# RWKV-style time mixing with decayed state, then a rotated SwiGLU block

A Trainium2 kernel in raw Bass, and a series of changes to it. Each change is traced through the code, then its result is given.

The kernel processes 1024 tokens in `G` = 4 groups of 256: `turn(0, first=True)`, a device loop over the middle groups, and `turn(G - 1, last=True)`. Each engine has its own program, and turn `g` overlaps the time mixing of group `g` with the feed-forward work on the group before it. The eight PSUM banks are shared between stages through constants such as `MIX_BANK`, `WD_BANK` and `OUT_BANK`, and counting semaphores order each write of a bank against the previous read. The first turn also prepares the down weights: the tensor engine's `rotate_down` fills a bank, the vector engine's `scale_down` moves it to `wdown`, and `wd_high` on the scalar engine and `split_low` on GPSIMD split it into a high and a low part. Before the loop the tensor engine waits for all the split weights.

## The inputs

The reference program's inputs, by name, type and shape:

~~~text
L0_attn_hidden: float32 [1, 1024, 256]
L0_attn_time_maa_x: float32 [1, 1, 256]
L0_attn_time_maa_w: float32 [1, 1, 256]
L0_attn_time_maa_k: float32 [1, 1, 256]
L0_attn_time_maa_v: float32 [1, 1, 256]
L0_attn_time_maa_r: float32 [1, 1, 256]
L0_attn_time_maa_g: float32 [1, 1, 256]
L0_attn_time_maa_w1: float32 [256, 160]
L0_attn_time_maa_w2: float32 [5, 32, 256]
L0_attn_time_decay: float32 [1, 1, 256]
L0_attn_time_decay_w1: float32 [256, 64]
L0_attn_time_decay_w2: float32 [64, 256]
L0_attn_time_faaaa: float32 [4, 64]
L0_attn_W_r: float32 [256, 256]
L0_attn_W_k: float32 [256, 256]
L0_attn_W_v: float32 [256, 256]
L0_attn_W_g: float32 [256, 256]
L0_attn_W_o: float32 [256, 256]
L0_attn_ln_gamma: float32 [256]
L0_attn_ln_beta: float32 [256]
L0_ffn_SU_ug: float32 [256]
L0_ffn_SU_dp: float32 [1024]
L0_ffn_Wscale_ug: float32 [2048]
L0_ffn_Wscale_dp: float32 [256]
L0_ffn_W_up: float32 [1024, 256]
L0_ffn_W_gate: float32 [1024, 256]
L0_ffn_W_down: float32 [256, 1024]
~~~

## The kernel

This version passes the check below. Parts that the changes do not touch are left out, as marked.

~~~python
from contextlib import ExitStack
import concourse.bass as bass
from concourse import mybir
F32 = mybir.dt.float32
F32R = mybir.dt.float32r
U32 = mybir.dt.uint32
ACT = mybir.ActivationFunctionType
ALU = mybir.AluOpType
T = 1024
C = 256
P = 128
CH = C // P
HS = 64
HEADS = C // HS
TG = 256
G = T // TG
Q = 128
J = TG // Q
DMIX = 32
DDEC = 64
INTER = 1024
IT = INTER // P
LEVELS = [1, 2, 4, 8, 16, 32, 64]
HALF = Q // 2
FFN_SCALE = 64.0
GN_EPS = 1e-05 * 8.0 ** 2
LN_EPS = 1e-05
VEC = {}
# ... lines 29 to 34 left out
VCOLS = _at
CONST = {}
# ... lines 37 to 40 left out
CCOLS = _at
PART = {"w": 0, "k": 1, "v": 2, "r": 3, "g": 4}
MIXES = ["w", "k", "r", "v", "g"]
Z_BANK = 5
MIX_BANK = {"w": 6, "k": 1, "r": 0, "v": 7, "g": 5}
DEC1_BANK = 6
DEC2_BANK = 0
PROJ_BANK = {"k": 1, "r": 4, "v": 5, "g": 6}
LEVEL_BANK = [3, 4]
DIAG_BANK = 0
KT_BANK = 1
OUT_BANK = 2
STATE_BANK = [0, 4]
NT_BANK = 3
WO_BANK = 2
UG_BANK = [5, 6]
WD_BANK = [2, 7]
FFN_BANK = 7
DOWN_AT = [0, 2, 5]
HB = 4
LAST_BANK = [7, 2]
def wait_last(eng, sem, value):
    if not isinstance(value, int) or value > 0:
        eng.wait_ge(sem, value)
def build(nc, d):
    with ExitStack() as ctx:
        def sb(name, shape, dt=F32):
            return ctx.enter_context(nc.sbuf_tensor(name, shape, dt))
        def sem(name):
            return ctx.enter_context(nc.semaphore(name))
        def moment_tiles(name, n):
            return {k: sb(f"{name}_{k}", [P, n]) for k in ("sum", "diff", "m2", "sq", "mean", "var", "m2n")}
        bank = [ctx.enter_context(nc.psum_tensor(f"bank{i}", [P, 512], F32)) for i in range(8)]
        xT = sb("xT", [P, CH, TG + 1])
# ... lines 75 to 83 left out
        wgate = sb("wgate", [P, CH, INTER])
        wdownT = sb("wdownT", [P, IT, C])
        wdown = sb("wdown", [P, IT, C])
        wsrow = sb("wsrow", [P, C])
        const = sb("const", [P, CCOLS])
        had, had_neg, ident, heads, masks = (const[:, CONST[n][0]:CONST[n][1]] for n in CONST)
# ... lines 90 to 105 left out
        A = sb("A", [P, J * CH, 2, Q])
        kT = sb("kT", [P, J, CH, P])
        S = sb("S", [P, CH, P])
# ... lines 109 to 135 left out
        L = {n: sem(f"load_{n}") for n in ("vec", "w1", "w2", "dw", "W_k", "W_r", "W_v", "W_g", "W_o", "wup",
# ... lines 137 to 223 left out
        def flat(t):
            return t[:].rearrange("p c t -> p (c t)")
        def half(b, c):
            return bank[b][:, c * TG:(c + 1) * TG]
        def halves(b):
            return bank[b][:, :].rearrange("p (c t) -> p c t", c=2)
        block = ctx.enter_context(nc.Block())
        @block.sync
        def _(sp):
# ... lines 233 to 235 left out
            for n in "krvg":
                sp.dma_start(proj[n][:], d["W_" + n]).then_inc(L["W_" + n], 16)
            sp.dma_start(wdownT[:], d["wdown"]).then_inc(L["wdown"], 16)
            sp.dma_start(const[:], d["const"]).then_inc(L["const"], 16)
            def load_xT(g):
# ... lines 241 to 248 left out
            load_xT(1)
            sp.dma_start(wsrow[:], d["wsrow"].to_broadcast([P, C])).then_inc(L["wsrow"], 16)
            sp.dma_start(wup[:], d["wup"]).then_inc(L["wup"], 16)
            sp.dma_start(wgate[:], d["wgate"]).then_inc(L["wgate"], 16)
# ... lines 253 to 268 left out
        def _(pool):
# ... lines 270 to 279 left out
            def mix_add(g, i):
                pool.wait_ge(mixed_ready, 5 * g + i + 1)
                wait_last(pool, {"w": dec1_psum, "k": k_psum, "r": r_psum, "v": v_psum, "g": g_psum}[MIXES[i]], g)
                nc.gpsimd.tensor_tensor(xm[MIXES[i]][:], mixed[:, i % 2], now, ALU.add).then_inc(xm_ready, 1)
# ... lines 284 to 298 left out
            def rsqrt1(g):
                pool.wait_ge(var1_ready, g + 1)
                wait_last(pool, y_ready, g)
                nc.gpsimd.tensor_tensor(rs1[:], m1["var"][:], neghalf[:, 0:J], ALU.pow).then_inc(rs1_ready, 1)
            def rsqrt2(r):
                pool.wait_ge(var2_ready, r + 1)
                pool.wait_ge(out_ready, r)
                nc.gpsimd.tensor_tensor(rs2[:], m2["var"][:], neghalf[:, 0:J], ALU.pow).then_inc(rs2_ready, 1)
            def split_low(parts, w, high_ready, highs, done, lo=0, hi=None):
                pool.wait_ge(high_ready, highs)
                nc.gpsimd.tensor_tensor(parts[1][:, lo:hi], w[:, lo:hi], parts[0][:, lo:hi].bitcast(F32),
                                        ALU.subtract).then_inc(done, 1)
            def h_low(r, it):
                pool.wait_ge(hh_ready, IT * r + it + 1)
                if it == 0:
                    pool.wait_ge(dn_psum, r)
                nc.gpsimd.tensor_tensor(hs[1][:, it], h[:, it % HB], hs[0][:, it].bitcast(F32), ALU.subtract).then_inc(
                    hl_ready, 1)
            def turn(g, first=False, last=False):
                for n in range(7):
                    scale_k(g, n)
                    if first and 2 <= n <= 5:
                        mix_add(1, n - 2)
                    elif not first and n >= 2:
                        h_low(g, n - 2)
                if first:
                    split_low(wu, wup, whi_ready, 1, wu_lo_ready)
                    split_low(wd, wdown, wd_hi_ready, 1, wd_lo_ready, 0, 6)
                else:
                    h_low(g, 5)
                    h_low(g, 6)
                    if not last:
                        h_low(g, 7)
                group_rsqrt(g)
                if first:
                    mix_add(1, 4)
                    split_low(wg, wgate, whi_ready, 2, wg_lo_ready)
                    split_low(wd, wdown, wd_hi_ready, 2, wd_lo_ready, 6, IT)
                elif last:
                    h_low(g, 7)
                else:
                    for i in range(5):
                        if i == 4:
                            rsqrt2(g)
                        mix_add(g + 1, i)
                rsqrt1(g)
                if last:
                    rsqrt2(g)
            for i in range(5):
                mix_add(0, i)
            turn(0, first=True)
            with pool.Fori(1, G - 1) as g:
                turn(g)
            turn(G - 1, last=True)
            for it in range(IT):
                h_low(G, it)
            for j in range(J):
                rsqrt2(G + j)
        @block.scalar
        def _(act):
            act.dma_start(vec[:], d["vec"]).then_inc(L["vec"], 16)
            act.dma_start(w2[:], d["w2"]).then_inc(L["w2"], 16)
            act.dma_start(w2g[:], d["w2g"]).then_inc(L["w2"], 16)
            act.dma_start(dw2[:], d["dw2"]).then_inc(L["dw"], 16)
            def z(g):
                act.wait_ge(z_psum, g + 1)
                wait_last(act, mix_psum, 5 * g)
                nc.scalar.activation(zt[:], half(Z_BANK, 0), ACT.Tanh)
                nc.scalar.activation(ztg[:], bank[Z_BANK][0:DMIX, TG:2 * TG], ACT.Tanh).then_inc(z_tanh, 1)
            def decay_tanh(g):
                act.wait_ge(dec1_psum, g + 1)
                wait_last(act, dec2_psum, g)
                nc.scalar.activation(tdec[:], bank[DEC1_BANK][0:DDEC, 0:TG], ACT.Tanh).then_inc(dec1_tanh, 1)
            def k_out(g):
                act.wait_ge(k_psum, g + 1)
                wait_last(act, kT_psum, g)
                wait_last(act, k_scaled, 7 * g)
                nc.scalar.copy(kq[:], halves(PROJ_BANK["k"])).then_inc(k_ready, 1)
            def decay(g):
                act.wait_ge(dec2_psum, g + 1)
                wait_last(act, w_ready, g)
                for c in range(CH):
                    last = nc.scalar.activation(edec[:, c], half(DEC2_BANK, c), ACT.Exp, bias=vcol("decay", c))
                last.then_inc(exp_ready, 1)
                act.wait_ge(exp_ready, g + 1)
# ... lines 384 to 386 left out
            def r_out(g):
                act.wait_ge(r_psum, g + 1)
                wait_last(act, q_scaled, 7 * g)
                wait_last(act, o_psum, 2 * g)
                for e in range(2):
                    lo, hi = e * HS, (e + 1) * HS
                    last = nc.scalar.copy(rq[lo:hi, :, e], halves(PROJ_BANK["r"])[lo:hi])
                last.then_inc(r_ready, 1)
            def v_out(g):
                act.wait_ge(v_psum, g + 1)
                wait_last(act, st_psum, 2 * g)
                nc.scalar.copy(vs[:], halves(PROJ_BANK["v"])).then_inc(v_ready, 1)
            def g_out(g):
                act.wait_ge(g_psum, g + 1)
                wait_last(act, og_ready, g)
                nc.scalar.activation(gT[:], halves(PROJ_BANK["g"]), ACT.Silu).then_inc(g_ready, 1)
            def bonus_out(g):
                act.wait_ge(bonus_psum, g + 1)
                wait_last(act, diag_written, g)
                nc.scalar.copy(bonus[:], bank[DIAG_BANK][:, 0:J * CH * 2].rearrange("p (a e) -> p a e", e=2)).then_inc(
                    bonus_copied, 1)
            def kT_out(g):
                act.wait_ge(kT_psum, g + 1)
                wait_last(act, st_psum, 2 * g)
                nc.scalar.copy(kT[:], bank[KT_BANK][:].rearrange("p (j c n) -> p j c n", j=J, c=CH)).then_inc(kT_ready, 1)
            def affine(g):
                act.wait_ge(nT_psum, g + 1)
                wait_last(act, og_ready, g)
                for c in range(CH):
                    last = nc.scalar.activation(nT[:, c], half(NT_BANK, c), ACT.Identity, bias=vcol("beta", c),
                                                scale=vcol("gamma", c))
                last.then_inc(nT_ready, 1)
            def y_signed(r):
                act.wait_ge(yT_psum, r + 1)
                act.wait_ge(yu_ready, r)
                nc.scalar.activation(ya[:], half(FFN_BANK, 0), ACT.Copy, scale=vcol("su_ug", 0)).then_inc(ya_ready, 1)
            def x_rotated(r):
                act.wait_ge(xh_psum, r + 1)
                act.wait_ge(ug_psum, IT * r)
                s = 1.0 / (C ** 0.5 * FFN_SCALE)
                nc.scalar.mul(xh[0][:, 0], half(FFN_BANK, 0), s)
                nc.scalar.mul(xh[0][:, 1], half(FFN_BANK, 1), -s).then_inc(xh_ready, 1)
            def silu(r, it):
                act.wait_ge(ug_psum, IT * r + it + 1)
# ... lines 431 to 433 left out
            def split_high(name, parts, w):
                act.wait_ge(L[name], 16)
                nc.scalar.copy(parts[0][:], w[:]).then_inc(whi_ready, 1)
            def wd_high(pairs, lo, hi):
                act.wait_ge(wd_ready, pairs)
                nc.scalar.copy(wd[0][:, lo:hi], wdown[:, lo:hi]).then_inc(wd_hi_ready, 1)
            def h_high(r, it):
                act.wait_ge(h_ready, IT * r + it + 1)
# ... lines 442 to 444 left out
            def silus(r, first=0, end=IT):
                for it in range(first, end):
                    silu(r, it)
                    if it > first:
                        h_high(r, it - 1)
                h_high(r, end - 1)
            def turn(g, first=False, last=False):
                if first:
                    bonus_out(0)
                    z(1)
                    split_high("wup", wu, wup)
                    split_high("wgate", wg, wgate)
                else:
                    x_rotated(g)
                    bonus_out(g)
                    silus(g, 0, 5 if last else IT)
                    if last:
                        silus(g, 5, 6)
                kT_out(g)
                if first:
                    decay_tanh(1)
                    wd_high(3, 0, 6)
                    k_out(1)
                    wd_high(4, 6, IT)
                    affine(0)
                    decay(1)
                    r_out(1)
                    v_out(1)
                    g_out(1)
                    y_signed(1)
                elif last:
                    silus(g, 6, 7)
                    silus(g, 7, IT)
                    affine(g)
                    y_signed(g + 1)
                else:
                    z(g + 1)
                    affine(g)
                    decay_tanh(g + 1)
                    k_out(g + 1)
                    decay(g + 1)
                    r_out(g + 1)
                    v_out(g + 1)
                    y_signed(g + 1)
                    g_out(g + 1)
            act.wait_ge(zeroed, 1)
# ... lines 491 to 508 left out
        def _(dve):
            def token_mix(g):
# ... lines 511 to 517 left out
                last.then_inc(xxx_ready, 1)
            def mix(g, i):
                dve.wait_ge(mix_psum, 5 * g + i + 1)
                wait_last(dve, xm_ready, 5 * g + max(i - 1, 0))
                for c in range(CH):
                    last = nc.vector.scalar_tensor_tensor(mixed[:, i % 2, c], half(MIX_BANK[MIXES[i]], c),
                                                          vcol("maa_" + MIXES[i], c), xx[:, c], ALU.add, ALU.mult)
                last.then_inc(mixed_ready, 1)
# ... lines 526 to 533 left out
            def diagonal(g):
# ... lines 535 to 537 left out
                nc.vector.tensor_tensor(A[:].rearrange("p a e t -> p (a e) t"),
                                        ident.rearrange("p (a t) -> p a t", a=1).to_broadcast([P, n, Q]),
                                        bonus[:].rearrange("p a (e t) -> p (a e) t", t=1).to_broadcast([P, n, Q]),
                                        ALU.mult).then_inc(diag_written, 1)
            def level(g, n, between=None):
                Ln = LEVELS[n]
                nb = TG // (2 * Ln)
                dve.wait_ge(level_psum, 7 * g + n + 1)
                if n == 0:
                    dve.wait_ge(w_ready, g + 1)
                else:
                    dve.wait_ge(wprod, 7 * g + n)
                    dve.wait_ge(q_scaled, 7 * g + n)
                w4 = wdec[n][:].rearrange("p c (b e) -> p c b e", e=2)
                for e in range(2):
                    lo, hi = e * HS, (e + 1) * HS
                    qq = rq[lo:hi, :, e].rearrange("p c (b e l) -> p c b e l", e=2, l=Ln)[:, :, :, 1]
                    last = nc.vector.tensor_tensor(qq, qq, w4[lo:hi, :, :, 0:1].to_broadcast([HS, CH, nb, Ln]), ALU.mult)
                last.then_inc(q_scaled, 1)
                if n == 0:
                    diagonal(g)
                    dve.wait_ge(diag_written, g + 1)
                else:
                    dve.wait_ge(A_copied, 7 * g + n)
                nc.vector.tensor_tensor(wdec[n + 1][:], w4[:, :, :, 0], w4[:, :, :, 1], ALU.mult).then_inc(wprod, 1)
                if between is not None:
                    between()
                m0 = HALF * n
                nbq = Q // (2 * Ln)
                m = J * CH * 2
                nc.vector.copy_predicated(
                    A[:].rearrange("p a e (b h l) -> p (a e) b h l", h=2, l=Ln)[:, :, :, 1],
                    masks[:, m0:m0 + HALF].bitcast(U32).rearrange("p (a b l) -> p a b l", a=1, l=Ln).to_broadcast(
                        [P, m, nbq, Ln]),
                    bank[LEVEL_BANK[n % 2]][:].rearrange("p (a b l) -> p a b l", a=m, l=Ln)).then_inc(A_copied, 1)
            def state(g, j):
                dve.wait_ge(st_psum, 2 * g + j + 1)
# ... lines 575 to 584 left out
            def moments(g, stat, m, n, eps, parts_done, var_ready):
# ... lines 586 to 593 left out
                nc.vector.tensor_tensor(m["var"][:], m["sq"][:], m["m2n"][:], ALU.add).then_inc(var_ready, 1)
                nc.vector.tensor_scalar(m["mean"][:], m["sum"][:], 0.5, None, ALU.mult).then_inc(parts_done, 1)
            heads_out = bank[OUT_BANK][:].rearrange("p (a n) -> p a n", n=HS)
            def per_head(t):
# ... lines 598 to 622 left out
            def residual1(g):
                dve.wait_ge(wo_psum, g + 1)
                wait_last(dve, y_ready, g)
                dve.wait_ge(xtok_loaded, 16 * g + 16)
                nc.vector.tensor_tensor(res[:], halves(WO_BANK), xtok[:], ALU.add).then_inc(res_ready, 1)
                dve.wait_ge(res_ready, g)
                moments1(g, res[:])
            def moments1(g, a):
                dve.wait_ge(wo_psum, g + 1)
                for j in range(J):
                    last = nc.vector.bn_stats(stat1[:, j], a[:, j])
                last.then_inc(stat1_done, 1)
                dve.wait_ge(stat1_done, g + 1)
                moments(g, stat1, m1, C, LN_EPS, mv1_done, var1_ready)
            def norm1(g, a):
# ... lines 638 to 644 left out
                last.then_inc(y_ready, 1)
            def rotate_down(s):
                a, o = ((wdownT, wdown), (wdown, wdownT))[s]
                if s == 0:
                    dve.wait_ge(L["wdown"], 16)
                else:
                    dve.wait_ge(wd_step, 1)
                a, o = (t[:].rearrange("p (b e l) c -> p b e (l c)", e=2, l=2 - s) for t in (a, o))
                nc.vector.tensor_tensor(o[:, :, 0], a[:, :, 0], a[:, :, 1], ALU.add)
                nc.vector.tensor_tensor(o[:, :, 1], a[:, :, 0], a[:, :, 1], ALU.subtract).then_inc(wd_step, 1)
            def scale_down(i):
                if i == 0:
                    dve.wait_ge(L["wsrow"], 16)
                    dve.wait_ge(wd_step, 2)
                dve.wait_ge(wd_psum, i + 1)
                for e in range(2):
                    it = 2 * i + e
                    last = nc.vector.scalar_tensor_tensor(wdown[:, it], half(WD_BANK[i // 3], e), sdu[:, it:it + 1], wsrow[:],
                                                          ALU.mult, ALU.mult)
                last.then_inc(wd_ready, 1)
            def y_butterfly(r):
                dve.wait_ge(ya_ready, r + 1)
                dve.wait_ge(xh_psum, r)
                nc.vector.scalar_tensor_tensor(yu[:, 0], half(FFN_BANK, 1), vcol("su_ug", 1), ya[:], ALU.mult, ALU.add)
                nc.vector.scalar_tensor_tensor(yu[:, 1], half(FFN_BANK, 1), vcol("su_ug", 1), ya[:], ALU.mult,
                                               ALU.subtract).then_inc(yu_ready, 1)
            def x_low(r):
                dve.wait_ge(xh_ready, r + 1)
                dve.wait_ge(ug_psum, IT * r)
                s = 1.0 / (C ** 0.5 * FFN_SCALE)
                for c in range(CH):
                    last = nc.vector.scalar_tensor_tensor(xh[1][:, c], half(FFN_BANK, c), -s if c else s,
                                                          xh[0][:, c].bitcast(F32), ALU.mult, ALU.subtract)
                last.then_inc(xl_ready, 1)
            def swiglu(r, it):
                dve.wait_ge(silu_ready, IT * r + it + 1)
                dve.wait_ge(hl_ready, IT * r + it + 1 - HB)
                nc.vector.scalar_tensor_tensor(h[:, it % HB], half(UG_BANK[it % 2], 0), wsu[:, it:it + 1], sg[:, it % 2],
                                               ALU.mult, ALU.mult).then_inc(h_ready, 1)
            def residual2(r):
                dve.wait_ge(dn_psum, r + 1)
                dve.wait_ge(out_ready, r)
                dve.wait_ge(y_ready, r)
                nc.vector.tensor_tensor(res2[:], halves(FFN_BANK), y[:], ALU.add).then_inc(res2_ready, 1)
# ... lines 689 to 692 left out
                last.then_inc(stat2_done, 1)
                dve.wait_ge(stat2_done, r)
                moments(r - 1, stat2, m2, C, LN_EPS, mv2_done, var2_ready)
            def norm2(r, a, j0=0, j1=J):
                dve.wait_ge(rs2_ready, r + 1)
                dve.wait_ge(mv2_done, 3 * r)
                dve.wait_ge(stored, 16 * min(r, G) if isinstance(r, int) else 16 * r)
                for j in range(j0, j1):
                    last = nc.vector.tensor_scalar(outs[:, j], a[:, j], m2["mean"][:, j:j + 1], rs2[:, j:j + 1],
                                                   ALU.subtract, ALU.mult)
                last.then_inc(out_ready, 1)
            def turn(g, first=False, last=False):
                if not first:
                    x_low(g)
                for n in range(7):
                    level(g, n, (lambda: swiglu(g, n - 1)) if not first and 1 <= n <= 5 else None)
                    if first:
                        if 1 <= n <= 4:
                            mix(1, n - 1)
                        if n in DOWN_AT:
                            scale_down(DOWN_AT.index(n))
                if not first:
                    swiglu(g, 5)
                if not first and not last:
                    swiglu(g, 6)
                    swiglu(g, 7)
                state(g, 0)
                if first:
                    scale_down(3)
                elif last:
                    swiglu(g, 6)
                else:
                    token_mix(g + 1)
                group_norm(g)
                if last:
                    swiglu(g, 7)
                else:
                    state(g, 1)
                    if not first:
                        mix(g + 1, 0)
                group_norm_apply(g)
                if first:
                    mix(1, 4)
                    gate(0)
                elif last:
                    gate(g)
                else:
                    mix(g + 1, 1)
                    residual2(g)
                    mix(g + 1, 2)
                    gate(g)
                    mix(g + 1, 3)
                    moments2(g, res2, res2_ready)
                    mix(g + 1, 4)
                    norm2(g, res2)
                if first or last:
                    moments1(g, halves(WO_BANK))
                    if last:
                        residual2(g)
                    norm1(g, halves(WO_BANK))
                else:
                    residual1(g)
                    norm1(g, res[:])
                if not last:
                    r_u_k(g + 1)
                y_butterfly(g + 1)
            dve.wait_ge(L["vec"], 16)
            nc.vector.tensor_scalar(wsu[:], vec[:, VEC["ws_up"]:VEC["ws_up"] + 2 * IT], FFN_SCALE, None, ALU.mult)
            nc.vector.tensor_scalar(sdu[:], vec[:, VEC["su_dp"]:VEC["su_dp"] + IT],
                                    1.0 / INTER ** 0.5, None, ALU.mult).then_inc(scales_ready, 1)
            dve.wait_ge(scales_ready, 1)
            dve.wait_ge(zeroed, 1)
            token_mix(0)
            for i in range(5):
                mix(0, i)
            rotate_down(0)
            rotate_down(1)
            r_u_k(0)
            token_mix(1)
# ... lines 772 to 778 left out
            for it in range(IT):
                swiglu(G, it)
                if it == 1:
                    norm2(G - 1, res2)
            for j in range(J):
                moments2(G + j, halves(LAST_BANK[j]), dn_psum, j, j + 1)
                norm2(G + j, halves(LAST_BANK[j]), j, j + 1)
        @block.tensor
        def _(pe):
            def loaded(name, count=16):
                pe.wait_ge(L[name], count)
            def keep_warm(n):
                for _ in range(n):
                    nc.tensor.matmul(bank[LEVEL_BANK[0]][:, 0:TG], xm["w"][:, 0, 0:P], xm["w"][:, 0], start=True, stop=True)
            def z(g):
                pe.wait_ge(xxx_ready, g + 1)
                if isinstance(g, int) and g == 1:
                    pe.wait_ge(v_ready, 1)
                elif not isinstance(g, int):
                    pe.wait_ge(h_ready, IT * g)
                for c in range(CH):
                    nc.tensor.matmul(half(Z_BANK, 0), w1[:, c, 0:P], xxx[:, c], start=c == 0, stop=c == CH - 1)
                for c in range(CH):
                    last = nc.tensor.matmul(bank[Z_BANK][0:DMIX, TG:2 * TG], w1[:, c, P:P + DMIX], xxx[:, c],
                                            start=c == 0, stop=c == CH - 1)
                last.then_inc(z_psum, 1)
            def mix(g, i, early=False):
                n = MIXES[i]
                f = PART[n]
                if i == 0:
                    pe.wait_ge(z_tanh, g + 1)
                    if early:
                        pe.wait_ge(g_ready, 1)
                elif n == "k" and not early:
                    wait_last(pe, kT_ready, g)
                elif n == "r":
                    if early:
                        pe.wait_ge(bonus_copied, 1)
                    else:
                        wait_last(pe, S_ready, 2 * g)
                elif n == "v":
                    wait_last(pe, res2_ready, g)
                lo, hi = (0, DMIX) if n == "g" else (f * DMIX, (f + 1) * DMIX)
                for c in range(CH):
                    w, zz = (w2g, ztg) if n == "g" else (w2, zt)
                    last = nc.tensor.matmul(half(MIX_BANK[n], c), w[lo:hi, c * P:(c + 1) * P], zz[lo:hi, :], start=True,
                                            stop=True, tile_position=(lo, 0))
                last.then_inc(mix_psum, 1)
            def dec1(g):
                pe.wait_ge(xm_ready, 5 * g + 1)
                for c in range(CH):
                    last = nc.tensor.matmul(bank[DEC1_BANK][0:DDEC, 0:TG], dw1[:, c], xm["w"][:, c], start=c == 0,
                                            stop=c == CH - 1)
                last.then_inc(dec1_psum, 1)
            def dec2(g):
                pe.wait_ge(dec1_tanh, g + 1)
                pe.wait_ge(mixed_ready, 5 * g + 3)
                for c in range(CH):
                    last = nc.tensor.matmul(half(DEC2_BANK, c), dw2[:, c * P:(c + 1) * P], tdec[:], start=True, stop=True)
                last.then_inc(dec2_psum, 1)
            def channels(g, n, done):
                i = MIXES.index(n)
                pe.wait_ge(xm_ready, 5 * g + i + 1)
                if n == "r":
                    wait_last(pe, S_ready, 2 * g)
                for a in range(CH):
                    for c in range(CH):
                        last = nc.tensor.matmul(half(PROJ_BANK[n], a), proj[n][:, c, a * P:(a + 1) * P], xm[n][:, c],
                                                start=c == 0, stop=c == CH - 1)
                last.then_inc(done, 1)
            def v(g):
                pe.wait_ge(xm_ready, 5 * g + 4)
                pe.wait_ge(mixed_ready, 5 * g + 5)
                for j in range(J):
                    for c in range(CH):
                        last = nc.tensor.matmul(half(PROJ_BANK["v"], j), xm["v"][:, c, j * Q:(j + 1) * Q],
                                                proj["v"][:, c], start=c == 0, stop=c == CH - 1)
                last.then_inc(v_psum, 1)
            def diagonal(g):
                pe.wait_ge(ruk_ready, g + 1)
                pe.wait_ge(w_ready, g + 1)
                for a in range(J * CH):
                    j, c = divmod(a, CH)
                    last = nc.tensor.matmul(bank[DIAG_BANK][:, 2 * a:2 * a + 2], ruk[:, c, j * Q:(j + 1) * Q], heads,
                                            start=True, stop=True)
                last.then_inc(bonus_psum, 1)
            def level(g, n):
                Ln = LEVELS[n]
                if n == 0:
                    pe.wait_ge(k_ready, g + 1)
                    pe.wait_ge(r_ready, g + 1)
                    wait_last(pe, nT_ready, g)
                elif n == 1:
                    pe.wait_ge(q_scaled, 7 * g + 1)
                    pe.wait_ge(k_scaled, 7 * g + 1)
                    pe.wait_ge(ruk_ready, g + 1)
                else:
                    pe.wait_ge(q_scaled, 7 * g + n)
                    pe.wait_ge(k_scaled, 7 * g + n)
                    pe.wait_ge(A_copied, 7 * g + n - 1)
                for a in range(J * CH):
                    j, c = divmod(a, CH)
                    qq = rq[:, c, :, j * Q:(j + 1) * Q].rearrange("p e (b h l) -> p e b h l", h=2, l=Ln)[:, :, :, 1]
                    last = nc.tensor.matmul(
                        bank[LEVEL_BANK[n % 2]][:, a * Q:(a + 1) * Q].rearrange("p (e b l) -> p e b l", e=2, l=Ln),
                        kq[:, c, j * Q:(j + 1) * Q], qq, start=True, stop=True)
                last.then_inc(level_psum, 1)
            def k_transpose(g, first):
                pe.wait_ge(k_scaled, 7 * g + 7)
                if first:
                    pe.wait_ge(mixed_ready, 5 + 2)
                for a in range(J * CH):
                    j, c = divmod(a, CH)
                    last = nc.tensor.transpose(bank[KT_BANK][:, a * P:(a + 1) * P], kq[:, c, j * Q:(j + 1) * Q], ident)
                last.then_inc(kT_psum, 1)
            def chunk(g, j, first):
                if j == 0:
                    if first:
                        pe.wait_ge(wd_ready, 3)
                    pe.wait_ge(A_copied, 7 * g + 7)
                    pe.wait_ge(q_scaled, 7 * g + 7)
                    pe.wait_ge(v_ready, g + 1)
                    wait_last(pe, y_ready, g)
                wait_last(pe, S_ready, 2 * g + j)
                for c in range(CH):
                    at = j * C + c * P
                    for e in range(2):
                        nc.tensor.matmul(bank[OUT_BANK][:, at + e * HS:at + (e + 1) * HS], rq[:, c, e, j * Q:(j + 1) * Q],
                                         S[:, c, e * HS:(e + 1) * HS], start=True, stop=False)
                        last = nc.tensor.matmul(bank[OUT_BANK][:, at + e * HS:at + (e + 1) * HS], A[:, j * CH + c, e],
                                                vs[:, j, c * P + e * HS:c * P + (e + 1) * HS], start=False, stop=True)
                last.then_inc(o_psum, 1)
                if j == 0:
                    pe.wait_ge(kT_ready, g + 1)
                    pe.wait_ge(bonus_copied, g + 1)
                    if first:
                        pe.wait_ge(mixed_ready, 5 + 3)
                for c in range(CH):
                    last = nc.tensor.matmul(bank[STATE_BANK[j]][:, c * P:(c + 1) * P], kT[:, j, c],
                                            vs[:, j, c * P:(c + 1) * P], start=True, stop=True)
                last.then_inc(st_psum, 1)
            def norm_transpose(g):
                pe.wait_ge(norm_ready, g + 1)
                for c in range(CH):
                    for j in range(J):
                        last = nc.tensor.transpose(bank[NT_BANK][:, c * TG + j * Q:c * TG + (j + 1) * Q],
                                                   norm[:, j, c * P:(c + 1) * P], ident)
                last.then_inc(nT_psum, 1)
            def w_o(g, add_x=False):
                if add_x:
                    pe.wait_ge(norm_ready, g + 1)
                    pe.wait_ge(xtok_loaded, 16 * g + 16)
                    nc.tensor.matmul(bank[WO_BANK][:], ident, flat(xtok), start=True, stop=False)
                pe.wait_ge(og_ready, g + 1)
                for j in range(J):
                    for c in range(CH):
                        last = nc.tensor.matmul(half(WO_BANK, j), og[:, c, j * Q:(j + 1) * Q], proj["o"][:, c],
                                                start=c == 0 and not add_x,
                                                stop=c == CH - 1 and (j == J - 1 or not add_x))
                last.then_inc(wo_psum, 1)
            def rotate_down(i):
                if i == 0:
                    pe.wait_ge(wd_step, 2)
                else:
                    pe.wait_ge(wd_ready, i)
                if i == 3:
                    pe.wait_ge(mixed_ready, 5 + 4)
                for e, m in enumerate((had, had_neg if i >= 2 else had)):
                    t = 4 * e + 2 * (i % 2)
                    last = nc.tensor.matmul(bank[WD_BANK[i // 3]][:], m, wdownT[:, t:t + 2].rearrange("p a c -> p (a c)"),
                                            start=e == 0, stop=e == 1)
                last.then_inc(wd_psum, 1)
            def y_transpose(r, first=False, last=False):
                pe.wait_ge(y_ready, r)
                if first:
                    pe.wait_ge(wd_ready, IT // 2)
                elif not last:
                    pe.wait_ge(mixed_ready, 5 * r + 4)
                pe.wait_ge(res2_ready, r)
                for c in range(CH):
                    for j in range(J):
                        last = nc.tensor.transpose(bank[FFN_BANK][:, c * TG + j * Q:c * TG + (j + 1) * Q],
                                                   y[:, j, c * P:(c + 1) * P], ident)
                last.then_inc(yT_psum, 1)
            def rotate_x(r):
                pe.wait_ge(yu_ready, r + 1)
                nc.tensor.matmul(bank[FFN_BANK][:], had, yu[:].rearrange("p c t -> p (c t)"), start=True,
                                 stop=True).then_inc(xh_psum, 1)
            def up_gate(r, it):
                if it == 0:
                    pe.wait_ge(xl_ready, r + 1)
                if it <= 1 and (not isinstance(r, int) or r < G):
                    pe.wait_ge((v_ready, g_ready)[it], r + 1)
                pe.wait_ge(h_ready, IT * r + max(it - 1, 0))
                b = UG_BANK[it % 2]
                for e, w in enumerate((wu, wg)):
                    terms = [(c, wp, xp) for c in range(CH) for wp, xp in ((1, 0), (0, 1), (0, 0))]
                    for n, (c, wp, xp) in enumerate(terms):
                        last = nc.tensor.matmul(half(b, e), w[wp][:, c, it * P:(it + 1) * P], xh[xp][:, c], start=n == 0,
                                                stop=n == len(terms) - 1)
                last.then_inc(ug_psum, 1)
            def down(r, j, first=0, end=IT, b=FFN_BANK, add_y=False):
                if add_y:
                    nc.tensor.matmul(half(b, j), ident, y[:, j], start=True, stop=False)
                for it in range(first, end):
                    if j == 0:
                        pe.wait_ge(hl_ready, IT * r + it + 1)
                    for hp, wp in ((1, 0), (0, 1), (0, 0)):
                        last = nc.tensor.matmul(half(b, j), hs[hp][:, it, j * Q:(j + 1) * Q], wd[wp][:, it],
                                                start=it == 0 and hp == 1 and not add_y,
                                                stop=it == IT - 1 and hp == wp == 0)
                if end == IT and (j == J - 1 or add_y):
                    last.then_inc(dn_psum, 1)
            def turn(g, first=False, last=False):
                if not first:
                    rotate_x(g)
                diagonal(g)
                for n in range(7):
                    level(g, n)
                    if first:
                        if n == 0:
                            z(1)
                        elif n <= 4:
                            mix(1, n - 1, early=True)
                        elif n == 6:
                            dec1(1)
                        if n in DOWN_AT:
                            rotate_down(DOWN_AT.index(n))
                    elif not last or n <= 4:
                        up_gate(g, n)
                    elif n == 6:
                        up_gate(g, 5)
                if not first and not last:
                    up_gate(g, 7)
                k_transpose(g, first)
                chunk(g, 0, first)
                if first:
                    rotate_down(3)
                    chunk(0, 1, first)
                    channels(1, "k", k_psum)
                    dec2(1)
                    mix(1, 4, early=True)
                    norm_transpose(0)
                    channels(1, "r", r_psum)
                    loaded("W_o")
                    w_o(0, add_x=True)
                    v(1)
                    channels(1, "g", g_psum)
                    keep_warm(2)
                    y_transpose(1, first=True)
                    keep_warm(3)
                elif last:
                    up_gate(g, 6)
                    chunk(g, 1, first)
                    up_gate(g, 7)
                    down(g, 0, 0, 7)
                    norm_transpose(g)
                    down(g, 0, 7)
                    down(g, 1, 0, 3)
                    w_o(g, add_x=True)
                    down(g, 1, 3)
                    keep_warm(4)
                    y_transpose(G, last=True)
                    keep_warm(3)
                else:
                    down(g, 0)
                    chunk(g, 1, first)
                    z(g + 1)
                    down(g, 1, 0, 3)
                    mix(g + 1, 0)
                    down(g, 1, 3, 5)
                    mix(g + 1, 1)
                    down(g, 1, 5)
                    norm_transpose(g)
                    for i in range(2, 5):
                        mix(g + 1, i)
                    dec1(g + 1)
                    channels(g + 1, "k", k_psum)
                    w_o(g)
                    dec2(g + 1)
                    channels(g + 1, "r", r_psum)
                    v(g + 1)
                    y_transpose(g + 1)
                    channels(g + 1, "g", g_psum)
            pe.wait_ge(warm_operand, 1)
            keep_warm(5)
            loaded("w1")
            z(0)
            keep_warm(2)
            loaded("w2", 32)
            for i in range(5):
                mix(0, i)
            loaded("dw", 32)
            dec1(0)
            loaded("W_k")
            channels(0, "k", k_psum)
            dec2(0)
            loaded("W_r")
            channels(0, "r", r_psum)
            loaded("W_v")
            v(0)
            loaded("W_g")
            channels(0, "g", g_psum)
            loaded("const")
            turn(0, first=True)
            pe.wait_ge(wu_lo_ready, 1)
            pe.wait_ge(wg_lo_ready, 1)
            pe.wait_ge(wd_lo_ready, 2)
            with pe.Fori(1, G - 1) as g:
                turn(g)
            turn(G - 1, last=True)
            rotate_x(G)
            keep_warm(3)
            for it in range(IT):
                up_gate(G, it)
            for j in range(J):
                down(G, j, b=LAST_BANK[j], add_y=True)
def _masks(np):
    s = np.arange(Q)[:, None]
    parts = []
    for n in LEVELS:
        t = np.arange(Q)
        t = t[(t // n) % 2 == 1][None, :]
        parts.append((s // (2 * n) == t // (2 * n)) & ((s // n) % 2 == 0))
    return np.concatenate(parts, axis=1).astype(np.float32)
# ... lines 1104 to 1108 left out
def kernel(**inputs):
# ... lines 1110 to 1114 left out
    A_, F_ = "L0_attn_", "L0_ffn_"
    def rows(m):
        return m.reshape(-1, P, m.shape[1]).transpose(1, 0, 2)
    def cols(v):
        return v.reshape(-1, P).T
# ... lines 1120 to 1138 left out
    d = {k: nc.dram_tensor(f"{k}_dram", v.shape, _mybir.dt.from_np(v.dtype), kind="ExternalInput").ap()
         for k, v in arrays.items()}
    out = nc.dram_tensor("out_dram", (1, T, C), F32, kind="ExternalOutput").ap()
# ... lines 1142 to 1146 left out
~~~

## The check

Each version is built for the chip and then run in the instruction-level simulator with its race detector on. The run must end, and the outputs must be finite and agree with the reference within bounds. A version can fail by a data race (a PSUM bank conflict among them), a semaphore race, a deadlock, NaN or inf, wrong values, a read of memory that it has not written, or a refusal by the build. The simulator fills memory that was never written with NaN and refuses most reads of bytes that still belong to an earlier tile.

## Change 1, to the kernel above

~~~diff
--- before.py
+++ after.py
@@ -56,7 +56,7 @@
 UG_BANK = [5, 6]
 WD_BANK = [2, 7]
 FFN_BANK = 7
-DOWN_AT = [0, 2, 5]
+DOWN_AT = [0, 2]
 HB = 4
 LAST_BANK = [7, 2]
 def wait_last(eng, sem, value):
@@ -333,7 +333,6 @@
                 if first:
                     mix_add(1, 4)
                     split_low(wg, wgate, whi_ready, 2, wg_lo_ready)
-                    split_low(wd, wdown, wd_hi_ready, 2, wd_lo_ready, 6, IT)
                 elif last:
                     h_low(g, 7)
                 else:
@@ -342,6 +341,8 @@
                             rsqrt2(g)
                         mix_add(g + 1, i)
                 rsqrt1(g)
+                if first:
+                    split_low(wd, wdown, wd_hi_ready, 2, wd_lo_ready, 6, IT)
                 if last:
                     rsqrt2(g)
             for i in range(5):
@@ -465,13 +466,13 @@
                     decay_tanh(1)
                     wd_high(3, 0, 6)
                     k_out(1)
-                    wd_high(4, 6, IT)
                     affine(0)
                     decay(1)
                     r_out(1)
                     v_out(1)
                     g_out(1)
                     y_signed(1)
+                    wd_high(4, 6, IT)
                 elif last:
                     silus(g, 6, 7)
                     silus(g, 7, IT)
@@ -659,7 +660,7 @@
                 dve.wait_ge(wd_psum, i + 1)
                 for e in range(2):
                     it = 2 * i + e
-                    last = nc.vector.scalar_tensor_tensor(wdown[:, it], half(WD_BANK[i // 3], e), sdu[:, it:it + 1], wsrow[:],
+                    last = nc.vector.scalar_tensor_tensor(wdown[:, it], half(WD_BANK[i // 2], e), sdu[:, it:it + 1], wsrow[:],
                                                           ALU.mult, ALU.mult)
                 last.then_inc(wd_ready, 1)
             def y_butterfly(r):
@@ -705,20 +706,20 @@
                 if not first:
                     x_low(g)
                 for n in range(7):
-                    level(g, n, (lambda: swiglu(g, n - 1)) if not first and 1 <= n <= 5 else None)
+                    level(g, n, (lambda: swiglu(g, n - 1)) if not first and 1 <= n <= (5 if last else 6) else None)
                     if first:
                         if 1 <= n <= 4:
                             mix(1, n - 1)
                         if n in DOWN_AT:
                             scale_down(DOWN_AT.index(n))
-                if not first:
+                if last:
                     swiglu(g, 5)
-                if not first and not last:
+                elif not first:
                     swiglu(g, 6)
                     swiglu(g, 7)
                 state(g, 0)
                 if first:
-                    scale_down(3)
+                    scale_down(2)
                 elif last:
                     swiglu(g, 6)
                 else:
@@ -749,6 +750,8 @@
                     moments1(g, halves(WO_BANK))
                     if last:
                         residual2(g)
+                    else:
+                        scale_down(3)
                     norm1(g, halves(WO_BANK))
                 else:
                     residual1(g)
@@ -894,7 +897,7 @@
             def chunk(g, j, first):
                 if j == 0:
                     if first:
-                        pe.wait_ge(wd_ready, 3)
+                        pe.wait_ge(wd_ready, 2)
                     pe.wait_ge(A_copied, 7 * g + 7)
                     pe.wait_ge(q_scaled, 7 * g + 7)
                     pe.wait_ge(v_ready, g + 1)
@@ -941,11 +944,11 @@
                     pe.wait_ge(wd_step, 2)
                 else:
                     pe.wait_ge(wd_ready, i)
-                if i == 3:
+                if i == 2:
                     pe.wait_ge(mixed_ready, 5 + 4)
                 for e, m in enumerate((had, had_neg if i >= 2 else had)):
                     t = 4 * e + 2 * (i % 2)
-                    last = nc.tensor.matmul(bank[WD_BANK[i // 3]][:], m, wdownT[:, t:t + 2].rearrange("p a c -> p (a c)"),
+                    last = nc.tensor.matmul(bank[WD_BANK[i // 2]][:], m, wdownT[:, t:t + 2].rearrange("p a c -> p (a c)"),
                                             start=e == 0, stop=e == 1)
                 last.then_inc(wd_psum, 1)
             def y_transpose(r, first=False, last=False):
@@ -1013,7 +1016,7 @@
                 k_transpose(g, first)
                 chunk(g, 0, first)
                 if first:
-                    rotate_down(3)
+                    rotate_down(2)
                     chunk(0, 1, first)
                     channels(1, "k", k_psum)
                     dec2(1)
@@ -1024,7 +1027,7 @@
                     w_o(0, add_x=True)
                     v(1)
                     channels(1, "g", g_psum)
-                    keep_warm(2)
+                    rotate_down(3)
                     y_transpose(1, first=True)
                     keep_warm(3)
                 elif last:
~~~

The change splits the four `rotate_down`/`scale_down` steps evenly over banks 2 and 7, runs the last pair later in the first turn with its `wd_high` and `split_low`, and moves one `swiglu` into level 6. Two things are to be checked: whether every use of bank 7 up to `y_transpose(1)` waits for the previous reader, and whether the waits on `wd_ready`, `wd_hi_ready` and `y_ready` form no cycle.

With `i // 2`, steps 2 and 3 use bank 7. In the first turn `mix(1, 3, early=True)` writes it first, behind the wait of `v(0)` for `mixed_ready` 5; the vector engine's `mix(1, 3)` reads it and brings `mixed_ready` to 9, for which `rotate_down(2)` waits. `rotate_down(3)` waits for `wd_ready` 3, raised by `scale_down(2)`, and `y_transpose(1, first=True)` waits for `IT // 2` = 4, raised by `scale_down(3)`. Every write of bank 7 follows the previous read. Bank 2 keeps steps 0 and 1, which the `wd_ready` wait of 2 in `chunk` covers.

`scale_down(2)`, now behind `state(0, 0)`, needs `rotate_down(2)`, issued after `chunk(0, 0)`; its `wd_ready` 3 releases `wd_high(3, 0, 6)`, which stands behind `kT_out(0)`, and through it the first `wd` split, which precedes `group_rsqrt(0)`. The vector engine runs `moments1`, `scale_down(3)`, then `norm1`. `scale_down(3)` needs `rotate_down(3)`, issued after `channels(1, "g", g_psum)`, whose input depends on `mix(1, 4)`, already done before `moments1`. From there `y_ready` 1 releases `y_transpose(1)`, then `y_signed(1)`, then `wd_high(4, 6, IT)`, which raises `wd_hi_ready` to 2 for the moved `split_low`. `rsqrt1(0)` now precedes that `split_low` and waits for `var1_ready`, raised inside `moments1`. The chain runs one way.

In the middle turns `swiglu(g, 5)` in level 6 needs `up_gate(g, 5)`, issued before `level(g, 6)`; the last turn issues it after `level(g, 6)` and keeps `swiglu(g, 5)` behind the levels.

Verdict: it passes the check.

Result: the version passed the check.

## Change 2, to the kernel above

~~~diff
--- before.py
+++ after.py
@@ -1066,10 +1066,12 @@
             z(0)
             keep_warm(2)
             loaded("w2", 32)
-            for i in range(5):
+            for i in range(3):
                 mix(0, i)
             loaded("dw", 32)
             dec1(0)
+            mix(0, 3)
+            mix(0, 4)
             loaded("W_k")
             channels(0, "k", k_psum)
             dec2(0)
~~~

The change issues `dec1(0)`, with its wait for the `dw` loads, between `mix(0, 2)` and `mix(0, 3)` on the tensor engine, where it used to follow all five mixes. Two things are to be checked: whether the `xm_ready` wait in `dec1(0)` can be met before `mix(0, 3)` is issued, and whether `dec1(0)` writes bank 6 only after the `w` mix there has been read.

`dec1(0)` waits for `xm_ready` 1. That count comes from `mix_add(0, 0)`, which waits for `mixed_ready` 1; its `wait_last` on `dec1_psum` has value 0 and emits no wait. `mixed_ready` 1 comes from the vector engine's `mix(0, 0)`, which waits for `mix_psum` 1, and its `wait_last` on `xm_ready` is also 0. `mix_psum` 1 is raised by the tensor engine's `mix(0, 0)`, which still stands ahead of `dec1(0)`. `mix(0, 3)` and `mix(0, 4)` raise counts 4 and 5, which nothing in this chain needs, so the wait is met and both mixes are then issued.

Bank 6 is `MIX_BANK["w"]` and also `DEC1_BANK`. The vector engine reads its halves 0 and 1 in `mix(0, 0)`, and `last.then_inc(mixed_ready, 1)` sits on the second read. `xm_ready` 1 lies behind that increment, so `dec1(0)` writes after both reads. The two later mixes write banks 7 and 5, neither of them bank 6, and `dec2(0)` keeps its own waits for `dec1_tanh` 1 and `mixed_ready` 3.

Verdict: it passes the check.

Result: the version passed the check.

## Change 3, to the kernel above

~~~diff
--- before.py
+++ after.py
@@ -894,7 +894,7 @@
             def chunk(g, j, first):
                 if j == 0:
                     if first:
-                        pe.wait_ge(wd_ready, 3)
+                        pe.wait_ge(wd_ready, 2)
                     pe.wait_ge(A_copied, 7 * g + 7)
                     pe.wait_ge(q_scaled, 7 * g + 7)
                     pe.wait_ge(v_ready, g + 1)
@@ -941,7 +941,7 @@
                     pe.wait_ge(wd_step, 2)
                 else:
                     pe.wait_ge(wd_ready, i)
-                if i == 3:
+                if i == 2:
                     pe.wait_ge(mixed_ready, 5 + 4)
                 for e, m in enumerate((had, had_neg if i >= 2 else had)):
                     t = 4 * e + 2 * (i % 2)
~~~

The change lowers the `wd_ready` wait in the first `chunk` from 3 to 2 and moves the `mixed_ready` wait in `rotate_down` from step 3 to step 2. Two things are to be checked: whether `chunk(0, 0)` writes bank 2 only after `scale_down(2)` has read it, and whether `rotate_down(3)` writes bank 7 only after the vector engine has read the `v` mix there.

`WD_BANK[i // 3]` puts steps 0 to 2 in bank 2, which is also `OUT_BANK`. `scale_down(2)` reads step 2 and raises `wd_ready` to 3, one above the new wait of 2. The next line of `chunk`, `pe.wait_ge(A_copied, 7 * g + 7)`, asks for 7, and the seventh increment is on the `copy_predicated` of `level(0, 6)`. With `DOWN_AT = [0, 2, 5]` the vector engine issues `scale_down(2)` after `level(0, 5)` and before `level(0, 6)`. The Trainium skill's PSUM page calls VectorE's queue strict FIFO, so `A_copied` 7 lies behind the reads of `scale_down(2)`, and `chunk(0, 0)` writes bank 2 after them.

Step 3 uses bank 7, where `mix(1, 3)` on the vector engine reads the `v` mix and brings `mixed_ready` to 9. `rotate_down(2)` now waits for 9 and precedes `rotate_down(3)` in the tensor engine's program. `rotate_down(3)` also waits for `wd_ready` 3, raised after that read.

The earlier wait cannot block: both engines have their `mix(1, 3)` at level 4, and `rotate_down(2)` stands at level 5.

Verdict: it passes the check.

Result: the version passed the check.

## Change 4, on top of change 1

~~~diff
--- before.py
+++ after.py
@@ -1069,10 +1069,12 @@
             z(0)
             keep_warm(2)
             loaded("w2", 32)
-            for i in range(5):
+            for i in range(3):
                 mix(0, i)
             loaded("dw", 32)
             dec1(0)
+            mix(0, 3)
+            mix(0, 4)
             loaded("W_k")
             channels(0, "k", k_psum)
             dec2(0)
~~~

The change moves `dec1(0)` and its `dw` load wait ahead of `mix(0, 3)` and `mix(0, 4)` in the tensor engine's opening sequence. Two things are to be checked: whether bank 6 has been read by the vector engine's `mix(0, 0)` before `dec1(0)` writes it, and whether `mix_add(0, 0)` can raise `xm_ready` without either of the two mixes now issued later.

Bank 6 is written by the tensor engine's `mix(0, 0)` and read in two halves by the vector engine's `mix(0, 0)`, whose second read raises `mixed_ready` to 1. GPSIMD's `mix_add(0, 0)` starts on that count and raises `xm_ready` to 1, and `dec1(0)` opens with `pe.wait_ge(xm_ready, 5 * g + 1)`, which is 1 for group 0. Its matmuls into `DEC1_BANK` therefore follow both reads.

`mix_add(0, 0)` needs `mixed_ready` 1 and, with `g` = 0, no count of `dec1_psum`. The vector engine's `mix(0, 0)` needs `mix_psum` 1, raised by the first of the three mixes that remain in `for i in range(3):`. The later mixes give `mix_psum` 4 and 5; `mix(0, 3)` and `mix(0, 4)` on the vector engine ask for those, both behind `mix(0, 0)` there, and the scalar engine's `z(1)` asks for 5 in the first turn. `xm_ready` rises without them.

Between `mix(0, 2)` and `dec1(0)` stands only `loaded("dw", 32)`, which reads no tile. `mix(0, 3)` still writes bank 7 before `turn(0, first=True)`, and `v(0)` still waits for `mixed_ready` 5 ahead of that turn's uses of it.

Verdict: it passes the check.

Result: the version passed the check.

## Change 5, to the kernel above

~~~diff
--- before.py
+++ after.py
@@ -333,7 +333,6 @@
                 if first:
                     mix_add(1, 4)
                     split_low(wg, wgate, whi_ready, 2, wg_lo_ready)
-                    split_low(wd, wdown, wd_hi_ready, 2, wd_lo_ready, 6, IT)
                 elif last:
                     h_low(g, 7)
                 else:
@@ -342,6 +341,8 @@
                             rsqrt2(g)
                         mix_add(g + 1, i)
                 rsqrt1(g)
+                if first:
+                    split_low(wd, wdown, wd_hi_ready, 2, wd_lo_ready, 6, IT)
                 if last:
                     rsqrt2(g)
             for i in range(5):
~~~

The change moves the second `split_low` of `wd`, for tiles 6 to `IT`, from before `rsqrt1(0)` to after it in the first turn on GPSIMD. Two things are to be checked: whether `var1_ready` can reach 1 for `rsqrt1(0)` without that `split_low` having run, and whether every `down` reads `wd[1][:, 6:IT]` only after `wd_lo_ready` has reached 2.

`var1_ready` is raised in `moments`, called from `moments1`, which starts on `wo_psum` 1 from `w_o(0, add_x=True)`. The moved `split_low` raises one semaphore, `wd_lo_ready`, and the printed wait on it is `pe.wait_ge(wd_lo_ready, 2)`, which stands after `turn(0, first=True)`. `w_o(0, add_x=True)` is inside that turn, so it is issued ahead of the wait. On GPSIMD, `group_rsqrt(0)`, `mix_add(1, 4)` and the `wg` split still precede `rsqrt1(0)`. `var1_ready` 1 therefore arrives without the moved work, and `rsqrt1(0)` goes through.

`wd_lo_ready` gets one increment from the split of tiles 0 to 5 and one from the split of tiles 6 and 7. Both calls stay in the first turn, so the count still reaches 2. `down` is called in the `last` branch and the middle branch of `turn` and in the final loop, all after the wait for 2. The moved call still waits for `wd_hi_ready` 2, raised by `wd_high(4, 6, IT)` behind `wd_ready` 4, and `scale_down` runs in the first turn alone, so `wdown[:, 6:IT]` is not rewritten beneath it.

Verdict: it passes the check.

Result: the version passed the check.
